# A change to a kernel

A Trainium2 kernel in raw Bass. Each change is traced through the code before it is run; then its result is given, and at the end why.

## The inputs

The reference program's inputs, by name, type and shape:

~~~text
x: float32 [8, 256, 512]
cond_2048: float32 [8, 512]
L0_cond_coupling: float32 [512, 512]
L0_cond_bias: float32 [512]
L0_ffn_gate_up_packed: int32 [2816, 64]
L0_ffn_gate_up_scales: float16 [4, 2816]
L0_ffn_down_packed: int32 [512, 176]
L0_ffn_down_scales: float16 [11, 512]
~~~

## The kernel

This version passes the check below. Parts that the changes do not touch are left out, as marked.

~~~python
from contextlib import ExitStack
import numpy as np
import concourse.bass as bass
from concourse import mybir
F32 = mybir.dt.float32
F16 = mybir.dt.float16
I32 = mybir.dt.int32
ALU = mybir.AluOpType
ACT = mybir.ActivationFunctionType
AX = mybir.AxisListType
B, T, N = 8, 256, 512
I = 1408
P = 128
KT = N // P
HC = KT // 2
HB = HC * B
STEPS = 16
BLOCKS = T // STEPS
STAGES = 4 * STEPS
HS = STEPS // 2
TOK = STEPS * B
UNITS = I // P
UW = 2 * KT * P + N
COPIES = 2
DT, EPSILON, ALPHA, BETA, CLAMP = 0.01, 0.08, 0.7, 0.8, 20.0
S = 65536.0
CH = DT / 2
AH = CH * EPSILON
COEF = [CH, 2 * CH, CH / 3]
STAGE_COEF = [0, 0, 1, 2]
def linear_parts():
    r, p, q1, q2, q3, q4, one = np.eye(7)
    a, b = AH, BETA
    p2 = p + a * (q1 + ALPHA * one - b * p)
    p3 = p + a * (q2 + ALPHA * one - b * p2)
    p4 = p + 2 * a * (q3 + ALPHA * one - b * p3)
    p_next = (-p + p2 + 2 * p3 + p4 + a * (q4 + ALPHA * one - b * p4)) / 3
    return np.stack([q1 + CH * (r - p), q1 + CH * (r - p2), q1 + 2 * CH * (r - p3),
                     (-q1 + q2 + 2 * q3 + q4 + CH * (r - p4)) / 3, p_next])
LINEAR = linear_parts()
ROWS = len(LINEAR)
SUM_R_PARTS = (ROWS - 1) * KT
BY_R, BY_P, BY_Q1, BY_Q2, BY_Q3, BY_Q4, BY_ONE = range(7)
CUBE = [-COEF[STAGE_COEF[i]] / (3 * S * S) for i in range(4)]
SHIFT = [(COEF[STAGE_COEF[i]] + LINEAR[i, BY_Q1 + i]) / CUBE[i] for i in range(4)]
W_SCALE = 64.0
H_SCALE = 2.0 ** -9
Y_SCALE = W_SCALE * H_SCALE
UNPACK_BUFS = 3
FP4_BITS = 2.0 ** 14
EPS = 1e-6
FFN_FIRST = 2
GU_PARTS = 4
DOWN_PARTS = 4
DOWN_LAG = 5
START_LATE = 4
CATCH_UP = 6
def ffn_schedule(late, catch_up):
    gate_ups = [(u, j) for u in range(UNITS) for j in range(2 * GU_PARTS * KT)]
    downs = [(u, j) for u in range(UNITS) for j in range(2 * DOWN_PARTS)]
    down_cost = N // 2 // P
    even = (len(gate_ups) + down_cost * (len(downs) - 2 * DOWN_PARTS)) / STAGES
    at, done, budget, s = {}, {}, 0.0, FFN_FIRST
    while gate_ups or downs:
# ... lines 65 to 80 left out
    def __init__(self, late, catch_up):
        self.pe, gate_up = ffn_schedule(late, catch_up)
        self.silu = {s + 1: u for u, s in gate_up.items()}
        self.h32 = {s + 2: u for u, s in gate_up.items()}
        self.hh = {s + 3: u for u, s in gate_up.items()}
        self.hl = {s + 4: u for u, s in gate_up.items()}
        self.norm_sum = max(self.pe) + 1
        self.norm_root = self.norm_sum + 1
        busy = set(self.h32) | set(self.hl) | {s + STAGES for s in (*self.h32, *self.hl)}
        free = [s for s in range(self.norm_sum + 3, 2 * STAGES) if s not in busy]
        self.norm_out = {s: n for n, s in enumerate(free[:KT])}
        self.end = max(self.norm_out) + 1
    def rest(self):
        return [{s: x for s, x in part.items() if s >= STAGES} for part in
                (self.pe, self.silu, self.h32, self.hh, self.hl)] + [self.norm_sum]
SCHEDULE = Schedule(0, 0)
FIRST_SCHEDULE = Schedule(START_LATE, CATCH_UP)
assert FIRST_SCHEDULE.rest() == SCHEDULE.rest()
assert UNITS % 2 == 1
class Signals:
    def __init__(self, new, tag, parity):
        self.parity = parity
        made = []
        def sem(name):
            made.append(new(f"{name}_{tag}"))
            return made[-1]
        self.q_ready = sem("q_ready")
        self.tanh_hi = sem("tanh_hi")
        self.tanh_32 = sem("tanh_32")
        self.tanh_lo = sem("tanh_lo")
        self.products = sem("products")
        self.squared = sem("squared")
        self.cubed = sem("cubed")
        self.local_in = sem("local_in")
        self.clipped = sem("clipped")
        self.linear0 = sem("linear0")
        self.pool_local = sem("pool_local")
        self.pool_link = sem("pool_link")
        self.p_ready = sem("p_ready")
        self.sum_r_ready = sem("sum_r_ready")
        self.drive_lo = sem("drive_lo")
        self.drive_hi = sem("drive_hi")
        self.xh_ready = sem("xh_ready")
        self.xl_ready = sem("xl_ready")
        self.gu_ready = sem("gu_ready")
        self.silu_ready = sem("silu_ready")
# ... lines 127 to 129 left out
        self.down_done = sem("down_done")
        self.sumsq_ready = sem("sumsq_ready")
        self.rinv_ready = sem("rinv_ready")
        self.out_ready = sem("out_ready")
        self.xres_in = sem("xres_in")
# ... lines 135 to 137 left out
def program(nc, x, drive, cond_t, coupling_t, bias_t, packed, scales, out):
    ctx = ExitStack()
    def sb(name, shape, dt=F32):
        return ctx.enter_context(nc.sbuf_tensor(name, shape, dt))
    def sem(name):
        return ctx.enter_context(nc.semaphore(name))
    with ctx:
        coup = sb("coup", [P, KT, N])
        wscan = sb("wscan", [P, 3, 2, KT, N], F16)
        hist = sb("hist", [P, KT, STEPS, B])
        q_raw = sb("q_raw", [P, KT, B])
        q_stage = [sb(f"q_stage{i}", [P, KT, B]) for i in (2, 3, 4)]
        p_state = sb("p_state", [P, KT, B])
        p_term = sb("p_term", [P, KT, B])
        p_sum = sb("p_sum", [P, KT, B])
        th = [sb(f"th{i}", [P, KT, 2, B], F16) for i in range(2)]
        t32 = sb("t32", [P, KT, B])
        q_sq = sb("q_sq", [P, KT, B])
        q_cub = sb("q_cub", [P, KT, B])
        by = {n: sb(f"by_{n}", [P, ROWS, KT, B]) for n in ("p", "q1", "q2", "q3")}
        constant = sb("constant", [P, ROWS, KT])
        term = sb("term", [P, ROWS, KT, B])
        sum_r = sb("sum_r", [P, STEPS, ROWS, KT, B])
        linear0 = sb("linear0", [P, KT, B])
        sum_p = sb("sum_p", [P, ROWS, KT, B])
        sum_q1 = sb("sum_q1", [P, ROWS, KT, B])
        sum_q2 = sb("sum_q2", [P, ROWS, KT, B])
        sum_q3 = sb("sum_q3", [P, ROWS, KT, B])
        bias = sb("bias", [P, KT])
        dr = sb("dr", [P, STEPS, KT, B])
        wffn = sb("wffn", [P, UNITS, 2, UW], F16)
        raw = [sb(f"raw{i}", [P, UW], I32) for i in range(UNPACK_BUFS)]
# ... lines 170 to 186 left out
        APART = 256
        scan_ps = ctx.enter_context(nc.psum_tensor("scan_ps", [P, 6 * APART], F32))
        gu_ps = [ctx.enter_context(nc.psum_tensor(f"gu_ps{i}", [P, 512], F32)) for i in range(2)]
        y_ps = [ctx.enter_context(nc.psum_tensor(f"y_ps{i}", [P, N], F32)) for i in range(2)]
        wide_prod, three = [], []
        for half in range(2):
# ... lines 193 to 196 left out
        local_ps = scan_ps[:, 2 * APART:4 * APART].rearrange("p (h r) -> p h r", h=2)[:, :, 0:HB]
        def halves(tile):
            return tile.rearrange("p (h c) b -> p h (c b)", h=2)
        scan_in = sem("scan_in")
# ... lines 201 to 213 left out
        def wait_unit(engine, name, f, g, u):
            if u >= 2:
                engine.wait_ge(name(f), u - 1)
            elif g:
                engine.wait_ge(name(g), UNITS - 1 + u)
        def gate_up(pe, f, g, u, j):
# ... lines 220 to 226 left out
            if u == 0 and half == 0 and which == 0:
                pe.wait_ge(f.xl_ready, kt + 1)
            i = nc.tensor.matmul(gu_ps[b][:, half * P:(half + 1) * P], wffn[:, u, part, col:col + P],
                                 tokens[f.parity][:, kt, :], start=(r == 0), stop=(r == GU_PARTS * KT - 1))
            if j == 2 * GU_PARTS * KT - 1:
                i.then_inc(f.gu_ready, 1)
        def down(pe, f, u, j):
            b = (u + f.parity) % 2
            if j == 0:
                pe.wait_ge(f.hl_ready, u + 1)
            which, half = divmod(j, 2)
            part, h = ((0, hh), (0, hl), (1, hh), (1, hl))[which]
            cols = slice(half * N // 2, (half + 1) * N // 2)
            i = nc.tensor.matmul(y_ps[f.parity][:, cols], h[b][:, :], wffn[:, u, part, 2 * KT * P:][:, cols],
                                 start=(u == 0 and j == 0), stop=(u == UNITS - 1 and which == DOWN_PARTS - 1),
                                 skip_group_check=True)
            if j == 2 * DOWN_PARTS - 1:
                i.then_inc(f.down_done, 1)
        def ffn_silu(act, f, g, u):
            b = (u + f.parity) % 2
            act.wait_ge(f.gu_ready, u + 1)
            wait_unit(act, lambda s: s.h32_ready, f, g, u)
            nc.scalar.activation(silu[b][:, :], gu_ps[b][:, 0:P], ACT.Silu,
                                 scale=1.0 / W_SCALE).then_inc(f.silu_ready, 1)
        def ffn_h32(dve, f, g, u):
            b = (u + f.parity) % 2
            dve.wait_ge(f.silu_ready, u + 1)
            wait_unit(dve, lambda s: s.hl_ready, f, g, u)
            nc.vector.scalar_tensor_tensor(h32[b][:, :], gu_ps[b][:, P:2 * P], H_SCALE / W_SCALE,
                                           silu[b][:, :], ALU.mult, ALU.mult).then_inc(f.h32_ready, 1)
        def ffn_hh(act, f, g, u):
            b = (u + f.parity) % 2
            act.wait_ge(f.h32_ready, u + 1)
            wait_unit(act, lambda s: s.down_done, f, g, u)
            nc.scalar.activation(hh[b][:, :], h32[b][:, :], ACT.Copy).then_inc(f.hh_ready, 1)
        def ffn_hl(dve, f, u):
            b = (u + f.parity) % 2
            dve.wait_ge(f.hh_ready, u + 1)
            nc.vector.tensor_tensor(hl[b][:, :], h32[b][:, :], hh[b][:, :], ALU.subtract).then_inc(f.hl_ready, 1)
        def hist_high(act, f, c):
            nc.scalar.activation(xh[f.parity][:, c, :], hist[:, c].rearrange("p t b -> p (t b)"), ACT.Copy,
                                 scale=1.0 / S).then_inc(f.xh_ready, 1)
        def hist_low(dve, f, c):
            dve.wait_ge(f.xh_ready, c + 1)
            nc.vector.scalar_tensor_tensor(xl[f.parity][:, c, :], hist[:, c].rearrange("p t b -> p (t b)"), 1.0 / S,
                                           xh[f.parity][:, c, :], ALU.mult, ALU.subtract).then_inc(f.xl_ready, 1)
        def norm_sum(act, f):
            act.wait_ge(f.down_done, UNITS)
            nc.scalar.activation(junk[:, :], y_ps[f.parity][:, :], ACT.Square,
                                 accum_out=sumsq[:, 0:1]).then_inc(f.sumsq_ready, 1)
        def norm_root(pool, f):
            pool.wait_ge(f.sumsq_ready, 1)
            nc.gpsimd.tensor_scalar(meansq[:, :], sumsq[:, :], 1.0 / N, EPS * Y_SCALE * Y_SCALE,
                                    ALU.mult, ALU.add).then_inc(f.rinv_ready, 1)
            pool.wait_ge(f.rinv_ready, 1)
            nc.gpsimd.tensor_tensor(rinv[:, :], meansq[:, :], mhalf[:, :], ALU.pow).then_inc(f.rinv_ready, 1)
        def norm_out(dve, f, n):
            if n == 0:
                dve.wait_ge(f.rinv_ready, 2)
                dve.wait_ge(f.xres_in, 16)
                dve.wait_ge(f.osb_free, 1)
            c = slice(n * P, (n + 1) * P)
            nc.vector.scalar_tensor_tensor(osb[:, c], y_ps[f.parity][:, c], rinv[:, 0:1], xres[:, c],
                                           ALU.mult, ALU.add).then_inc(f.out_ready, 1)
        def act_ffn(act, plan, f, g, s):
            if s in plan.silu:
                ffn_silu(act, f, g, plan.silu[s])
            if s in plan.hh:
                ffn_hh(act, f, g, plan.hh[s])
            if s == plan.norm_sum:
                norm_sum(act, f)
        def dve_ffn(dve, plan, f, g, s):
            if s in plan.h32:
                ffn_h32(dve, f, g, plan.h32[s])
            if s in plan.hl:
                ffn_hl(dve, f, plan.hl[s])
            if s in plan.norm_out:
                norm_out(dve, f, plan.norm_out[s])
        def pe_ffn(pe, plan, f, g, s):
            for kind, u, j in plan.pe.get(s, []):
                if kind == "gate_up":
                    gate_up(pe, f, g, u, j)
                else:
                    down(pe, f, u, j)
        def sum_drive(n, half, done):
            row, c = divmod(n, KT)
            steps = slice(half * HS, (half + 1) * HS)
            nc.scalar.activation(sum_r[:, steps, row, c, :], dr[:, steps, c, :], ACT.Identity,
                                 bias=constant[:, row, c:c + 1],
                                 scale=float(LINEAR[row, BY_R] * S)).then_inc(done, 1)
        def sp_store(sp, f, k):
            sp.wait_ge(f.out_ready, KT)
            sp.dma_start(x_rows(out, k), osb[:, :]).then_inc(stored, 16)
            sp.wait_ge(stored, 16)
            sp.sem_inc(stored, -16)
        def sp_residual(sp, f, k):
            sp.sem_inc(f.osb_free, 1)
            sp.dma_start(xres[:, :], x_rows(x, k)).then_inc(f.xres_in, 16)
        def x_rows(ap, k):
            return ap.rearrange("b (k t) n -> k t b n", t=STEPS)[k]
        with nc.Block() as block:
            @block.sync
            def _(sp):
                def load_unit(u):
                    b = u % UNPACK_BUFS
                    if u >= UNPACK_BUFS:
                        sp.wait_ge(dq_w32, u - UNPACK_BUFS + 1)
                    words = packed[u].unsqueeze(1)
                    sp.dma_start(raw[b][:, :], words.to_broadcast([P // 8, 8, UW])).then_inc(raw_in[b], 16)
                    sp.dma_start(sc[b][:, :], scales[u:u + 1, :].to_broadcast([P, UW])).then_inc(raw_in[b], 16)
                sp.dma_start(q_raw[:, :, :], cond_t).then_inc(scan_in, 16)
                sp.dma_start(bias[:, :], bias_t).then_inc(scan_in, 16)
                load_unit(0)
                for half in range(2):
                    sp.dma_start(dr[:, half * HS:(half + 1) * HS], drive[half]).then_inc(loaded, 16)
                load_unit(1)
                load_unit(2)
                sp.dma_start(coup[:, :, :], coupling_t).then_inc(coup_in, 16)
                for u in range(3, UNITS):
                    load_unit(u)
                sp.wait_ge(loaded, 32)
            @block.gpsimd
            def _(pool):
                nc.gpsimd.iota(shift[:, :], [[0, 1]], base=P - 1, channel_multiplier=-1).then_inc(iota_done, 1)
                for name, column in (("p", BY_P), ("q1", BY_Q1), ("q2", BY_Q2), ("q3", BY_Q3)):
                    for row in range(1, ROWS):
                        nc.gpsimd.memset(by[name][:, row], float(LINEAR[row, column]))
                nc.gpsimd.memset(mhalf[:, :], -0.5)
                for u in range(UNITS):
                    pool.wait_ge(dq_hi, u + 1)
                    nc.gpsimd.tensor_tensor(wffn[:, u, 1, :], w32[u % UNPACK_BUFS][:, :], wffn[:, u, 0, :],
                                            ALU.subtract).then_inc(dq_lo, 1)
            @block.scalar
            def _(act):
                nc.scalar.preload_act_table(ACT.Silu)
                act.wait_ge(loaded, 32)
                act.wait_ge(constants, ROWS)
                for n in range(SUM_R_PARTS):
                    sum_drive(n, 0, sums_set)
                for u in range(UNITS):
                    act.wait_ge(dq_w32, u + 1)
                    nc.scalar.activation(wffn[:, u, 0, :], w32[u % UNPACK_BUFS][:, :], ACT.Copy).then_inc(dq_hi, 1)
                    if u == 1:
                        act.wait_ge(coup_in, 16)
                        for n, coef in enumerate(COEF):
                            nc.scalar.activation(wscan[:, n, 0], coup[:, :, :], ACT.Copy,
                                                 scale=coef * S).then_inc(coup_hi, 1)
            @block.vector
            def _(dve):
                count = [0]
                def link(ins):
                    count[0] += 1
                    ins.then_inc(setup_link, 1)
                    dve.wait_ge(setup_link, count[0])
                dve.wait_ge(scan_in, 32)
                nc.vector.tensor_scalar(p_state[:, :, :], q_raw[:, :, :], S, None, ALU.mult)
                nc.vector.tensor_scalar(hist[:, :, STEPS - 1, :], q_raw[:, :, :], S, None, ALU.mult)
                for row in range(ROWS):
                    nc.vector.tensor_scalar(constant[:, row], bias[:, :], float(LINEAR[row, BY_R] * S),
                                            float(LINEAR[row, BY_ONE] * S), ALU.mult, ALU.add).then_inc(constants, 1)
                dve.wait_ge(constants, ROWS)
                for c in range(KT):
                    wide = constant[:, ROWS - 1, c:c + 1].unsqueeze(2).to_broadcast([P, STEPS, B])
                    nc.vector.tensor_copy(sum_r[:, :, ROWS - 1, c, :], wide)
                dve.wait_ge(iota_done, 1)
                link(nc.vector.tensor_scalar(shift[:, :], shift[:, :], 7, 2, ALU.bitwise_and,
                                             ALU.logical_shift_left))
                link(nc.vector.tensor_copy(q_raw[:, :, :], hist[:, :, STEPS - 1, :]))
                def unpack(u):
                    b = u % UNPACK_BUFS
                    bits = nib[u % 2]
                    dve.wait_ge(raw_in[b], 32 * (u // UNPACK_BUFS + 1))
                    link(nc.vector.tensor_scalar(bits[:, :], raw[b][:, :], shift[:, 0:1], -(1 << 28),
                                                 ALU.logical_shift_left, ALU.bitwise_and))
                    link(nc.vector.tensor_scalar(bits[:, :], bits[:, :], 3, 0x8E000000 - (1 << 32),
                                                 ALU.arith_shift_right, ALU.bitwise_and))
                    fp4 = bits[:, :].bitcast(F16).rearrange("p (n two) -> p n two", two=2)[:, :, 1]
                    if u >= UNPACK_BUFS:
                        dve.wait_ge(dq_lo, u - UNPACK_BUFS + 1)
                    nc.vector.scalar_tensor_tensor(w32[b][:, :], fp4, FP4_BITS * W_SCALE, sc[b][:, :],
                                                   ALU.mult, ALU.mult).then_inc(dq_w32, 1)
                for u in range(UNPACK_BUFS + 1):
                    unpack(u)
                dve.wait_ge(sums_set, SUM_R_PARTS)
                nc.vector.scalar_tensor_tensor(linear0[:, :, :], p_state[:, :, :], float(LINEAR[0, BY_P]),
                                               sum_r[:, 0, 0], ALU.mult, ALU.add)
                for n, coef in enumerate(COEF):
                    dve.wait_ge(coup_hi, n + 1)
                    nc.vector.scalar_tensor_tensor(wscan[:, n, 1], coup[:, :, :], coef * S, wscan[:, n, 0],
                                                   ALU.mult, ALU.subtract)
                for u in range(UNPACK_BUFS + 1, UNITS):
                    unpack(u)
        def jobs(now, before, ffn, rest, s):
            here = []
            if rest and STAGES + s < SCHEDULE.end:
                here.append((SCHEDULE, before, now, STAGES + s))
            if ffn:
                here.append((SCHEDULE, now, before, s) if rest else (FIRST_SCHEDULE, now, None, s))
            return here
        def sp_block(sp, k, now, before, ffn, rest):
            if before:
                sp.wait_ge(before.sum_r_ready, 2 * SUM_R_PARTS)
            sp.dma_start(dr[:, 0:HS], drive[2 * k + 2]).then_inc(now.drive_lo, 16)
            if rest:
                sp_store(sp, before, k - 2)
            if ffn:
                sp_residual(sp, now, k - 1)
            sp.wait_ge(now.sum_r_ready, SUM_R_PARTS)
            sp.dma_start(dr[:, HS:STEPS], drive[2 * k + 3]).then_inc(now.drive_hi, 16)
        def pe_block(pe, now, before, ffn, rest):
            def couple(s, part, k_half, n_half, tanh_parts=2):
# ... lines 438 to 450 left out
            for s in range(STAGES):
                pe.wait_ge(now.tanh_hi, 2 * s + 1)
                couple(s, 1, 0, 0, 1)
                if s:
                    pe.wait_ge(now.q_ready, 2 * s)
                elif before:
                    pe.wait_ge(before.q_ready, 2 * STAGES)
                couple(s, 1, 0, 1, 1)
                pe.wait_ge(now.tanh_hi, 2 * s + 2)
                couple(s, 1, 1, 0, 1)
                pe.wait_ge(now.tanh_lo, 2 * s + 1)
                couple(s, 0, 0, 0)
                couple(s, 0, 0, 1)
                pe.wait_ge(now.tanh_lo, 2 * s + 2)
                couple(s, 0, 1, 0).then_inc(now.products, 1)
                couple(s, 1, 1, 1)
# ... lines 467 to 469 left out
        def act_block(act, now, before, ffn, rest):
            for s in range(STAGES):
                q = q_raw if s % 4 == 0 else q_stage[s % 4 - 1]
                for half in range(2):
                    c = slice(half * HC, (half + 1) * HC)
                    if s:
                        act.wait_ge(now.q_ready, 2 * s - 1 + half)
                    elif before:
                        act.wait_ge(before.q_ready, 2 * STAGES - 1 + half)
                    nc.scalar.activation(th[s % 2][:, c, 0, :], q[:, c, :], ACT.Tanh,
                                         scale=1.0 / S).then_inc(now.tanh_hi, 1)
                    nc.scalar.activation(t32[:, c, :], q[:, c, :], ACT.Tanh,
                                         scale=1.0 / S).then_inc(now.tanh_32, 1)
                if ffn and s in (1, 2):
                    act.wait_ge(before.clipped, STEPS)
                    for c in range((s - 1) * HC, s * HC):
                        hist_high(act, now, c)
                if s == 1 and before:
                    act.wait_ge(before.drive_hi, 16)
                if s == 2 * SUM_R_PARTS:
                    act.wait_ge(now.drive_lo, 16)
                if s < 2 * SUM_R_PARTS and s % 2 == 1:
                    sum_drive(s // 2, 1, now.sum_r_ready)
                if s >= 2 * SUM_R_PARTS and s % 2 == 0:
                    sum_drive(s // 2 - SUM_R_PARTS, 0, now.sum_r_ready)
                for job in jobs(now, before, ffn, rest, s):
                    act_ffn(act, *job)
        def dve_block(dve, now, before, ffn, rest):
            linear = [linear0[:, :, :], sum_q1[:, 1], sum_q2[:, 2], sum_q3[:, 3]]
            for s in range(STAGES):
                t, i = divmod(s, 4)
                q = hist[:, :, (t - 1) % STEPS, :] if i == 0 else q_stage[i - 1][:, :, :]
                q_next = q_raw if i == 3 else q_stage[i]
                def square():
                    if i:
                        dve.wait_ge(now.q_ready, 2 * s)
                    elif t:
                        dve.wait_ge(now.clipped, t)
                    elif before:
                        dve.wait_ge(before.clipped, STEPS)
                    nc.vector.tensor_tensor(q_sq[:, :, :], q, q, ALU.mult).then_inc(now.squared, 1)
                def cube():
                    dve.wait_ge(now.squared, s + 1)
                    nc.vector.scalar_tensor_tensor(q_cub[:, :, :], q_sq[:, :, :], SHIFT[i], q,
                                                   ALU.add, ALU.mult).then_inc(now.cubed, 1)
                def low_part(half):
                    c = slice(half * HC, (half + 1) * HC)
                    dve.wait_ge(now.tanh_32, 2 * s + 1 + half)
                    nc.vector.tensor_tensor(th[s % 2][:, c, 1, :], t32[:, c, :], th[s % 2][:, c, 0, :],
                                            ALU.subtract).then_inc(now.tanh_lo, 1)
                if i:
                    square()
                    low_part(0)
                    cube()
                    low_part(1)
                else:
                    low_part(0)
                    square()
                    low_part(1)
                    cube()
                dve.wait_ge(now.cubed, s + 1)
                if i:
                    dve.wait_ge(now.pool_local, 3 * t + i)
                elif t:
                    dve.wait_ge(now.linear0, t)
                elif before:
                    dve.wait_ge(before.linear0, STEPS)
                nc.vector.scalar_tensor_tensor(local_ps, halves(q_cub[:, :, :]), CUBE[i], halves(linear[i]),
                                               ALU.mult, ALU.add).then_inc(now.local_in, 1)
                for job in jobs(now, before, ffn, rest, s):
                    dve_ffn(dve, *job)
                if ffn and s in (1, 2):
                    for c in range((s - 1) * HC, s * HC):
                        hist_low(dve, now, c)
                for half in range(2):
                    if half == 0 and i == 0:
                        dve.wait_ge(now.local_in, s + 1)
                    dve.wait_ge(now.products, 2 * s + 1 + half)
                    if half == 0 and i:
                        dve.wait_ge(now.local_in, s + 1)
                    nc.vector.tensor_reduce(q_next[:, half * HC:(half + 1) * HC, :], three[half], AX.X,
                                            ALU.add).then_inc(now.q_ready, 1)
                if i == 3:
                    dve.wait_ge(now.p_ready, t + 1)
                    if t + 1 == HS:
                        dve.wait_ge(now.sum_r_ready, SUM_R_PARTS)
                    if t + 1 == STEPS:
                        dve.wait_ge(now.sum_r_ready, 2 * SUM_R_PARTS)
                    nc.vector.scalar_tensor_tensor(linear0[:, :, :], p_state[:, :, :], float(LINEAR[0, BY_P]),
                                                   sum_r[:, (t + 1) % STEPS, 0], ALU.mult,
                                                   ALU.add).then_inc(now.linear0, 1)
                    dve.wait_ge(now.q_ready, 2 * s + 2)
                    if ffn and t == 0:
                        dve.wait_ge(now.xl_ready, KT)
                    nc.vector.tensor_scalar(hist[:, :, t, :], q_raw[:, :, :], -CLAMP * S, CLAMP * S,
                                            ALU.max, ALU.min).then_inc(now.clipped, 1)
        def pool_block(pool, now, before, ffn, rest):
            links, locals_done = [0], [0]
            def link(ins):
                links[0] += 1
                ins.then_inc(now.pool_link, 1)
                pool.wait_ge(now.pool_link, links[0])
            def to_dve(ins):
                locals_done[0] += 1
                ins.then_inc(now.pool_local, 1)
                pool.wait_ge(now.pool_local, locals_done[0])
            def add_times(to, x, name, base, first, signal):
                rows = slice(first, ROWS)
                wide = x.unsqueeze(1).to_broadcast([P, ROWS - first, KT, B])
                link(nc.gpsimd.tensor_tensor(term[:, rows], wide, by[name][:, rows], ALU.mult))
                signal(nc.gpsimd.tensor_tensor(to[:, rows], term[:, rows], base[:, rows], ALU.add))
            def ffn_part(s):
                for plan, f, _, at in jobs(now, before, ffn, rest, s):
                    if at == plan.norm_root:
                        norm_root(pool, f)
            for t in range(STEPS):
                if t == 0 and before:
                    pool.wait_ge(before.sum_r_ready, 2 * SUM_R_PARTS)
                if t == HS:
                    pool.wait_ge(now.sum_r_ready, SUM_R_PARTS)
                add_times(sum_p, p_state[:, :, :], "p", sum_r[:, t], 1, link)
                ffn_part(4 * t)
                if t:
                    pool.wait_ge(now.clipped, t)
                elif before:
                    pool.wait_ge(before.clipped, STEPS)
                add_times(sum_q1, hist[:, :, (t - 1) % STEPS, :], "q1", sum_p, 1, to_dve)
                ffn_part(4 * t + 1)
                pool.wait_ge(now.q_ready, 8 * t + 2)
                add_times(sum_q2, q_stage[0][:, :, :], "q2", sum_q1, 2, to_dve)
                ffn_part(4 * t + 2)
                pool.wait_ge(now.q_ready, 8 * t + 4)
                add_times(sum_q3, q_stage[1][:, :, :], "q3", sum_q2, 3, to_dve)
                ffn_part(4 * t + 3)
                pool.wait_ge(now.q_ready, 8 * t + 6)
                link(nc.gpsimd.tensor_scalar(p_term[:, :, :], q_stage[2][:, :, :], float(LINEAR[4, BY_Q4]), None,
                                             ALU.mult))
                link(nc.gpsimd.tensor_tensor(p_sum[:, :, :], p_term[:, :, :], sum_q3[:, 4], ALU.add))
                nc.gpsimd.tensor_scalar(p_state[:, :, :], p_sum[:, :, :], -CLAMP * S, CLAMP * S,
                                        ALU.max, ALU.min).then_inc(now.p_ready, 1)
                pool.wait_ge(now.p_ready, t + 1)
                if t == HS and before:
                    pool.wait_ge(now.xres_in, 16)
                    pool.wait_ge(now.down_done, 2)
                    pool.wait_ge(now.drive_lo, 16)
                    if rest:
                        pool.wait_ge(before.out_ready, KT)
                    nc.gpsimd.sem_clear(before.range)
        def sp_tail(sp, now, before):
            sp_store(sp, before, BLOCKS - 2)
            sp_residual(sp, now, BLOCKS - 1)
            sp_store(sp, now, BLOCKS - 1)
            sp.wait_ge(before.drive_hi, 16)
        def pe_tail(pe, now, before):
            for s in range(STAGES, SCHEDULE.end):
                pe_ffn(pe, SCHEDULE, before, now, s)
            for s in range(SCHEDULE.end):
                pe_ffn(pe, SCHEDULE, now, before, s)
        def act_tail(act, now, before):
            act.wait_ge(before.clipped, STEPS)
            for c in range(KT):
                hist_high(act, now, c)
            for s in range(STAGES, SCHEDULE.end):
                act_ffn(act, SCHEDULE, before, now, s)
            for s in range(SCHEDULE.end):
                act_ffn(act, SCHEDULE, now, before, s)
        def dve_tail(dve, now, before):
            for c in range(KT):
                hist_low(dve, now, c)
            for s in range(STAGES, SCHEDULE.end):
                dve_ffn(dve, SCHEDULE, before, now, s)
            for s in range(SCHEDULE.end):
                dve_ffn(dve, SCHEDULE, now, before, s)
        def pool_tail(pool, now, before):
            norm_root(pool, before)
            norm_root(pool, now)
# ... lines 646 to 648 left out
            def _(sp):
                sp_block(sp, 0, even, None, ffn=False, rest=False)
                sp_block(sp, 1, odd, even, ffn=True, rest=False)
                with sp.Fori(1, BLOCKS // 2) as pair:
                    sp_block(sp, 2 * pair, even, odd, ffn=True, rest=True)
                    sp_block(sp, 2 * pair + 1, odd, even, ffn=True, rest=True)
                sp_tail(sp, even, odd)
            @block.tensor
            def _(pe):
                pe_block(pe, even, None, ffn=False, rest=False)
                pe_block(pe, odd, even, ffn=True, rest=False)
                with pe.Fori(1, BLOCKS // 2):
                    pe_block(pe, even, odd, ffn=True, rest=True)
                    pe_block(pe, odd, even, ffn=True, rest=True)
                pe_tail(pe, even, odd)
            @block.scalar
            def _(act):
                act_block(act, even, None, ffn=False, rest=False)
                act_block(act, odd, even, ffn=True, rest=False)
                with act.Fori(1, BLOCKS // 2):
                    act_block(act, even, odd, ffn=True, rest=True)
                    act_block(act, odd, even, ffn=True, rest=True)
                act_tail(act, even, odd)
            @block.vector
            def _(dve):
                dve_block(dve, even, None, ffn=False, rest=False)
                dve_block(dve, odd, even, ffn=True, rest=False)
                with dve.Fori(1, BLOCKS // 2):
                    dve_block(dve, even, odd, ffn=True, rest=True)
                    dve_block(dve, odd, even, ffn=True, rest=True)
                dve_tail(dve, even, odd)
            @block.gpsimd
            def _(pool):
                pool_block(pool, even, None, ffn=False, rest=False)
                pool_block(pool, odd, even, ffn=True, rest=False)
                with pool.Fori(1, BLOCKS // 2):
                    pool_block(pool, even, odd, ffn=True, rest=True)
                    pool_block(pool, odd, even, ffn=True, rest=True)
                pool_tail(pool, even, odd)
def kernel(x, cond_2048, L0_cond_coupling, L0_cond_bias, L0_ffn_gate_up_packed, L0_ffn_gate_up_scales,
# ... lines 689 to 710 left out
    args = [nc.dram_tensor(name, a.shape, mybir.dt.from_np(a.dtype), kind="ExternalInput").ap()
            for name, a in arrays.items()]
    out = nc.dram_tensor("out", (B, T, N), F32, kind="ExternalOutput").ap()
# ... lines 714 to 717 left out
~~~

## The check

Each version is built for the chip and then run in the instruction-level simulator with its race detector on. The run must end, and the outputs must be finite and agree with the reference within bounds. A version can fail by a data race, a semaphore race, a deadlock, NaN or inf, wrong values, a read of memory that it has not written, or a refusal by the build. The simulator fills memory that was never written with NaN and refuses most reads of bytes that still belong to an earlier tile.

## Change 1, to the kernel above

~~~diff
--- before.py
+++ after.py
@@ -37,10 +37,22 @@
     p_next = (-p + p2 + 2 * p3 + p4 + a * (q4 + ALPHA * one - b * p4)) / 3
     return np.stack([q1 + CH * (r - p), q1 + CH * (r - p2), q1 + 2 * CH * (r - p3),
                      (-q1 + q2 + 2 * q3 + q4 + CH * (r - p4)) / 3, p_next])
-LINEAR = linear_parts()
-ROWS = len(LINEAR)
-SUM_R_PARTS = (ROWS - 1) * KT
 BY_R, BY_P, BY_Q1, BY_Q2, BY_Q3, BY_Q4, BY_ONE = range(7)
+P_SHIFT = ALPHA / BETA
+def shifted_parts():
+    linear = linear_parts()
+    linear[:, BY_ONE] += linear[:, BY_P] * P_SHIFT
+    linear[-1, BY_ONE] -= P_SHIFT
+    assert abs(linear[-1, BY_ONE]) < 1e-12 and linear[-1, BY_R] == 0
+    return linear
+LINEAR = shifted_parts()
+ROWS = len(LINEAR) - 1
+SUM_R_PARTS = ROWS * KT
+BY_OWN = [float(x) for x in LINEAR[-1]]
+P_UNIT = BY_OWN[BY_Q4]
+P_ROW = [float(LINEAR[i, BY_P] * P_UNIT) for i in range(ROWS)]
+P_SUM = [BY_OWN[BY_P] * P_UNIT / BY_OWN[BY_Q1], BY_OWN[BY_Q1] / BY_OWN[BY_Q2],
+         BY_OWN[BY_Q2] / BY_OWN[BY_Q3], BY_OWN[BY_Q3] / BY_OWN[BY_Q4]]
 CUBE = [-COEF[STAGE_COEF[i]] / (3 * S * S) for i in range(4)]
 SHIFT = [(COEF[STAGE_COEF[i]] + LINEAR[i, BY_Q1 + i]) / CUBE[i] for i in range(4)]
 W_SCALE = 64.0
@@ -49,6 +61,7 @@
 UNPACK_BUFS = 3
 FP4_BITS = 2.0 ** 14
 EPS = 1e-6
+LOCALS = STEPS * 27
 FFN_FIRST = 2
 GU_PARTS = 4
 DOWN_PARTS = 4
@@ -109,14 +122,8 @@
         self.tanh_32 = sem("tanh_32")
         self.tanh_lo = sem("tanh_lo")
         self.products = sem("products")
-        self.squared = sem("squared")
-        self.cubed = sem("cubed")
-        self.local_in = sem("local_in")
+        self.local = sem("local")
         self.clipped = sem("clipped")
-        self.linear0 = sem("linear0")
-        self.pool_local = sem("pool_local")
-        self.pool_link = sem("pool_link")
-        self.p_ready = sem("p_ready")
         self.sum_r_ready = sem("sum_r_ready")
         self.drive_lo = sem("drive_lo")
         self.drive_hi = sem("drive_hi")
@@ -148,21 +155,17 @@
         q_raw = sb("q_raw", [P, KT, B])
         q_stage = [sb(f"q_stage{i}", [P, KT, B]) for i in (2, 3, 4)]
         p_state = sb("p_state", [P, KT, B])
-        p_term = sb("p_term", [P, KT, B])
-        p_sum = sb("p_sum", [P, KT, B])
+        p_part = [sb(f"p_part{i}", [P, KT, B]) for i in range(4)]
         th = [sb(f"th{i}", [P, KT, 2, B], F16) for i in range(2)]
         t32 = sb("t32", [P, KT, B])
         q_sq = sb("q_sq", [P, KT, B])
         q_cub = sb("q_cub", [P, KT, B])
-        by = {n: sb(f"by_{n}", [P, ROWS, KT, B]) for n in ("p", "q1", "q2", "q3")}
         constant = sb("constant", [P, ROWS, KT])
-        term = sb("term", [P, ROWS, KT, B])
         sum_r = sb("sum_r", [P, STEPS, ROWS, KT, B])
-        linear0 = sb("linear0", [P, KT, B])
-        sum_p = sb("sum_p", [P, ROWS, KT, B])
-        sum_q1 = sb("sum_q1", [P, ROWS, KT, B])
-        sum_q2 = sb("sum_q2", [P, ROWS, KT, B])
-        sum_q3 = sb("sum_q3", [P, ROWS, KT, B])
+        with_p = [sb(f"with_p{i}", [P, KT, B]) for i in range(ROWS)]
+        with_q1 = [sb(f"with_q1_{i}", [P, KT, B]) for i in (1, 2, 3)]
+        with_q2 = [sb(f"with_q2_{i}", [P, KT, B]) for i in (2, 3)]
+        with_q3 = sb("with_q3", [P, KT, B])
         bias = sb("bias", [P, KT])
         dr = sb("dr", [P, STEPS, KT, B])
         wffn = sb("wffn", [P, UNITS, 2, UW], F16)
@@ -348,9 +351,6 @@
             @block.gpsimd
             def _(pool):
                 nc.gpsimd.iota(shift[:, :], [[0, 1]], base=P - 1, channel_multiplier=-1).then_inc(iota_done, 1)
-                for name, column in (("p", BY_P), ("q1", BY_Q1), ("q2", BY_Q2), ("q3", BY_Q3)):
-                    for row in range(1, ROWS):
-                        nc.gpsimd.memset(by[name][:, row], float(LINEAR[row, column]))
                 nc.gpsimd.memset(mhalf[:, :], -0.5)
                 for u in range(UNITS):
                     pool.wait_ge(dq_hi, u + 1)
@@ -379,15 +379,12 @@
                     ins.then_inc(setup_link, 1)
                     dve.wait_ge(setup_link, count[0])
                 dve.wait_ge(scan_in, 32)
-                nc.vector.tensor_scalar(p_state[:, :, :], q_raw[:, :, :], S, None, ALU.mult)
+                nc.vector.tensor_scalar(p_state[:, :, :], q_raw[:, :, :], -P_SHIFT, S / P_UNIT, ALU.add, ALU.mult)
                 nc.vector.tensor_scalar(hist[:, :, STEPS - 1, :], q_raw[:, :, :], S, None, ALU.mult)
                 for row in range(ROWS):
                     nc.vector.tensor_scalar(constant[:, row], bias[:, :], float(LINEAR[row, BY_R] * S),
                                             float(LINEAR[row, BY_ONE] * S), ALU.mult, ALU.add).then_inc(constants, 1)
                 dve.wait_ge(constants, ROWS)
-                for c in range(KT):
-                    wide = constant[:, ROWS - 1, c:c + 1].unsqueeze(2).to_broadcast([P, STEPS, B])
-                    nc.vector.tensor_copy(sum_r[:, :, ROWS - 1, c, :], wide)
                 dve.wait_ge(iota_done, 1)
                 link(nc.vector.tensor_scalar(shift[:, :], shift[:, :], 7, 2, ALU.bitwise_and,
                                              ALU.logical_shift_left))
@@ -408,8 +405,9 @@
                 for u in range(UNPACK_BUFS + 1):
                     unpack(u)
                 dve.wait_ge(sums_set, SUM_R_PARTS)
-                nc.vector.scalar_tensor_tensor(linear0[:, :, :], p_state[:, :, :], float(LINEAR[0, BY_P]),
-                                               sum_r[:, 0, 0], ALU.mult, ALU.add)
+                for row in (0, 1):
+                    nc.vector.scalar_tensor_tensor(with_p[row][:, :, :], p_state[:, :, :], P_ROW[row],
+                                                   sum_r[:, 0, row], ALU.mult, ALU.add)
                 for n, coef in enumerate(COEF):
                     dve.wait_ge(coup_hi, n + 1)
                     nc.vector.scalar_tensor_tensor(wscan[:, n, 1], coup[:, :, :], coef * S, wscan[:, n, 0],
@@ -495,126 +493,139 @@
                 for job in jobs(now, before, ffn, rest, s):
                     act_ffn(act, *job)
         def dve_block(dve, now, before, ffn, rest):
-            linear = [linear0[:, :, :], sum_q1[:, 1], sum_q2[:, 2], sum_q3[:, 3]]
-            for s in range(STAGES):
-                t, i = divmod(s, 4)
-                q = hist[:, :, (t - 1) % STEPS, :] if i == 0 else q_stage[i - 1][:, :, :]
+            linear = [with_p[0], with_q1[0], with_q2[0], with_q3]
+            count = [0]
+            def local(ins):
+                count[0] += 1
+                ins.then_inc(now.local, 1)
+                return count[0]
+            def add(to, x, factor, base):
+                return local(nc.vector.scalar_tensor_tensor(to, x, factor, base, ALU.mult, ALU.add))
+            def low_part(s, half):
+                c = slice(half * HC, (half + 1) * HC)
+                dve.wait_ge(now.tanh_32, 2 * s + 1 + half)
+                nc.vector.tensor_tensor(th[s % 2][:, c, 1, :], t32[:, c, :], th[s % 2][:, c, 0, :],
+                                        ALU.subtract).then_inc(now.tanh_lo, 1)
+            def square(q):
+                return local(nc.vector.tensor_tensor(q_sq[:, :, :], q, q, ALU.mult))
+            def cube(i, q):
+                return local(nc.vector.scalar_tensor_tensor(q_cub[:, :, :], q_sq[:, :, :], SHIFT[i], q,
+                                                            ALU.add, ALU.mult))
+            def cube_in(i):
+                return local(nc.vector.scalar_tensor_tensor(local_ps, halves(q_cub[:, :, :]), CUBE[i],
+                                                            halves(linear[i][:, :, :]), ALU.mult, ALU.add))
+            def add_p(row, step):
+                return add(with_p[row][:, :, :], p_state[:, :, :], P_ROW[row], sum_r[:, step % STEPS, row])
+            def finish(s):
+                i = s % 4
                 q_next = q_raw if i == 3 else q_stage[i]
-                def square():
-                    if i:
-                        dve.wait_ge(now.q_ready, 2 * s)
-                    elif t:
-                        dve.wait_ge(now.clipped, t)
-                    elif before:
-                        dve.wait_ge(before.clipped, STEPS)
-                    nc.vector.tensor_tensor(q_sq[:, :, :], q, q, ALU.mult).then_inc(now.squared, 1)
-                def cube():
-                    dve.wait_ge(now.squared, s + 1)
-                    nc.vector.scalar_tensor_tensor(q_cub[:, :, :], q_sq[:, :, :], SHIFT[i], q,
-                                                   ALU.add, ALU.mult).then_inc(now.cubed, 1)
-                def low_part(half):
-                    c = slice(half * HC, (half + 1) * HC)
-                    dve.wait_ge(now.tanh_32, 2 * s + 1 + half)
-                    nc.vector.tensor_tensor(th[s % 2][:, c, 1, :], t32[:, c, :], th[s % 2][:, c, 0, :],
-                                            ALU.subtract).then_inc(now.tanh_lo, 1)
-                if i:
-                    square()
-                    low_part(0)
-                    cube()
-                    low_part(1)
-                else:
-                    low_part(0)
-                    square()
-                    low_part(1)
-                    cube()
-                dve.wait_ge(now.cubed, s + 1)
-                if i:
-                    dve.wait_ge(now.pool_local, 3 * t + i)
-                elif t:
-                    dve.wait_ge(now.linear0, t)
-                elif before:
-                    dve.wait_ge(before.linear0, STEPS)
-                nc.vector.scalar_tensor_tensor(local_ps, halves(q_cub[:, :, :]), CUBE[i], halves(linear[i]),
-                                               ALU.mult, ALU.add).then_inc(now.local_in, 1)
                 for job in jobs(now, before, ffn, rest, s):
                     dve_ffn(dve, *job)
                 if ffn and s in (1, 2):
                     for c in range((s - 1) * HC, s * HC):
                         hist_low(dve, now, c)
+                dve.wait_ge(now.local, in_psum)
                 for half in range(2):
-                    if half == 0 and i == 0:
-                        dve.wait_ge(now.local_in, s + 1)
                     dve.wait_ge(now.products, 2 * s + 1 + half)
-                    if half == 0 and i:
-                        dve.wait_ge(now.local_in, s + 1)
                     nc.vector.tensor_reduce(q_next[:, half * HC:(half + 1) * HC, :], three[half], AX.X,
                                             ALU.add).then_inc(now.q_ready, 1)
-                if i == 3:
-                    dve.wait_ge(now.p_ready, t + 1)
-                    if t + 1 == HS:
-                        dve.wait_ge(now.sum_r_ready, SUM_R_PARTS)
-                    if t + 1 == STEPS:
-                        dve.wait_ge(now.sum_r_ready, 2 * SUM_R_PARTS)
-                    nc.vector.scalar_tensor_tensor(linear0[:, :, :], p_state[:, :, :], float(LINEAR[0, BY_P]),
-                                                   sum_r[:, (t + 1) % STEPS, 0], ALU.mult,
-                                                   ALU.add).then_inc(now.linear0, 1)
-                    dve.wait_ge(now.q_ready, 2 * s + 2)
-                    if ffn and t == 0:
-                        dve.wait_ge(now.xl_ready, KT)
-                    nc.vector.tensor_scalar(hist[:, :, t, :], q_raw[:, :, :], -CLAMP * S, CLAMP * S,
-                                            ALU.max, ALU.min).then_inc(now.clipped, 1)
+            for t in range(STEPS):
+                q1 = hist[:, :, (t - 1) % STEPS, :]
+                q2, q3, q4 = (x[:, :, :] for x in q_stage)
+                s = 4 * t
+                if t == 0 and before:
+                    dve.wait_ge(before.local, LOCALS)
+                if t == HS:
+                    dve.wait_ge(now.sum_r_ready, SUM_R_PARTS)
+                add_p(2, t)
+                low_part(s, 0)
+                if t:
+                    dve.wait_ge(now.clipped, t)
+                elif before:
+                    dve.wait_ge(before.clipped, STEPS)
+                squared = square(q1)
+                low_part(s, 1)
+                add_p(3, t)
+                dve.wait_ge(now.local, squared)
+                cubed = cube(0, q1)
+                add(with_q1[0][:, :, :], q1, float(LINEAR[1, BY_Q1]), with_p[1][:, :, :])
+                dve.wait_ge(now.local, cubed)
+                in_psum = cube_in(0)
+                finish(s)
+                s = 4 * t + 1
+                dve.wait_ge(now.q_ready, 2 * s)
+                squared = square(q2)
+                add(with_q1[1][:, :, :], q1, float(LINEAR[2, BY_Q1]), with_p[2][:, :, :])
+                dve.wait_ge(now.local, squared)
+                cubed = cube(1, q2)
+                low_part(s, 0)
+                dve.wait_ge(now.local, cubed)
+                in_psum = cube_in(1)
+                low_part(s, 1)
+                p1 = add(p_part[0][:, :, :], p_state[:, :, :], P_SUM[0], q1)
+                add(with_q1[2][:, :, :], q1, float(LINEAR[3, BY_Q1]), with_p[3][:, :, :])
+                add(with_q2[0][:, :, :], q2, float(LINEAR[2, BY_Q2]), with_q1[1][:, :, :])
+                finish(s)
+                s = 4 * t + 2
+                dve.wait_ge(now.q_ready, 2 * s)
+                squared = square(q3)
+                p2 = add(p_part[1][:, :, :], p_part[0][:, :, :], P_SUM[1], q2)
+                dve.wait_ge(now.local, squared)
+                cubed = cube(2, q3)
+                low_part(s, 0)
+                dve.wait_ge(now.local, cubed)
+                in_psum = cube_in(2)
+                low_part(s, 1)
+                added = add(with_q2[1][:, :, :], q2, float(LINEAR[3, BY_Q2]), with_q1[2][:, :, :])
+                p3 = add(p_part[2][:, :, :], p_part[1][:, :, :], P_SUM[2], q3)
+                dve.wait_ge(now.local, added)
+                add(with_q3[:, :, :], q3, float(LINEAR[3, BY_Q3]), with_q2[1][:, :, :])
+                finish(s)
+                s = 4 * t + 3
+                dve.wait_ge(now.q_ready, 2 * s)
+                squared = square(q4)
+                p4 = add(p_part[3][:, :, :], p_part[2][:, :, :], P_SUM[3], q4)
+                dve.wait_ge(now.local, squared)
+                cubed = cube(3, q4)
+                low_part(s, 0)
+                dve.wait_ge(now.local, p4)
+                p_next = local(nc.vector.tensor_scalar(p_state[:, :, :], p_part[3][:, :, :],
+                                                       (-CLAMP - P_SHIFT) * S / P_UNIT, (CLAMP - P_SHIFT) * S / P_UNIT,
+                                                       ALU.max, ALU.min))
+                dve.wait_ge(now.local, cubed)
+                in_psum = cube_in(3)
+                low_part(s, 1)
+                dve.wait_ge(now.local, p_next)
+                if t + 1 == HS:
+                    dve.wait_ge(now.sum_r_ready, KT)
+                if t + 1 == STEPS:
+                    dve.wait_ge(now.sum_r_ready, SUM_R_PARTS + KT)
+                add_p(0, t + 1)
+                finish(s)
+                if t + 1 == HS:
+                    dve.wait_ge(now.sum_r_ready, 2 * KT)
+                if t + 1 == STEPS:
+                    dve.wait_ge(now.sum_r_ready, 2 * SUM_R_PARTS)
+                add_p(1, t + 1)
+                dve.wait_ge(now.q_ready, 2 * s + 2)
+                if ffn and t == 0:
+                    dve.wait_ge(now.xl_ready, KT)
+                nc.vector.tensor_scalar(hist[:, :, t, :], q_raw[:, :, :], -CLAMP * S, CLAMP * S,
+                                        ALU.max, ALU.min).then_inc(now.clipped, 1)
+            assert count[0] == LOCALS
         def pool_block(pool, now, before, ffn, rest):
-            links, locals_done = [0], [0]
-            def link(ins):
-                links[0] += 1
-                ins.then_inc(now.pool_link, 1)
-                pool.wait_ge(now.pool_link, links[0])
-            def to_dve(ins):
-                locals_done[0] += 1
-                ins.then_inc(now.pool_local, 1)
-                pool.wait_ge(now.pool_local, locals_done[0])
-            def add_times(to, x, name, base, first, signal):
-                rows = slice(first, ROWS)
-                wide = x.unsqueeze(1).to_broadcast([P, ROWS - first, KT, B])
-                link(nc.gpsimd.tensor_tensor(term[:, rows], wide, by[name][:, rows], ALU.mult))
-                signal(nc.gpsimd.tensor_tensor(to[:, rows], term[:, rows], base[:, rows], ALU.add))
-            def ffn_part(s):
+            for s in range(STAGES):
                 for plan, f, _, at in jobs(now, before, ffn, rest, s):
                     if at == plan.norm_root:
                         norm_root(pool, f)
-            for t in range(STEPS):
-                if t == 0 and before:
-                    pool.wait_ge(before.sum_r_ready, 2 * SUM_R_PARTS)
-                if t == HS:
-                    pool.wait_ge(now.sum_r_ready, SUM_R_PARTS)
-                add_times(sum_p, p_state[:, :, :], "p", sum_r[:, t], 1, link)
-                ffn_part(4 * t)
-                if t:
-                    pool.wait_ge(now.clipped, t)
-                elif before:
-                    pool.wait_ge(before.clipped, STEPS)
-                add_times(sum_q1, hist[:, :, (t - 1) % STEPS, :], "q1", sum_p, 1, to_dve)
-                ffn_part(4 * t + 1)
-                pool.wait_ge(now.q_ready, 8 * t + 2)
-                add_times(sum_q2, q_stage[0][:, :, :], "q2", sum_q1, 2, to_dve)
-                ffn_part(4 * t + 2)
-                pool.wait_ge(now.q_ready, 8 * t + 4)
-                add_times(sum_q3, q_stage[1][:, :, :], "q3", sum_q2, 3, to_dve)
-                ffn_part(4 * t + 3)
-                pool.wait_ge(now.q_ready, 8 * t + 6)
-                link(nc.gpsimd.tensor_scalar(p_term[:, :, :], q_stage[2][:, :, :], float(LINEAR[4, BY_Q4]), None,
-                                             ALU.mult))
-                link(nc.gpsimd.tensor_tensor(p_sum[:, :, :], p_term[:, :, :], sum_q3[:, 4], ALU.add))
-                nc.gpsimd.tensor_scalar(p_state[:, :, :], p_sum[:, :, :], -CLAMP * S, CLAMP * S,
-                                        ALU.max, ALU.min).then_inc(now.p_ready, 1)
-                pool.wait_ge(now.p_ready, t + 1)
-                if t == HS and before:
-                    pool.wait_ge(now.xres_in, 16)
-                    pool.wait_ge(now.down_done, 2)
-                    pool.wait_ge(now.drive_lo, 16)
-                    if rest:
-                        pool.wait_ge(before.out_ready, KT)
-                    nc.gpsimd.sem_clear(before.range)
+            if before:
+                pool.wait_ge(now.clipped, HS)
+                pool.wait_ge(now.xres_in, 16)
+                pool.wait_ge(now.down_done, 2)
+                pool.wait_ge(now.drive_lo, 16)
+                if rest:
+                    pool.wait_ge(before.out_ready, KT)
+                nc.gpsimd.sem_clear(before.range)
         def sp_tail(sp, now, before):
             sp_store(sp, before, BLOCKS - 2)
             sp_residual(sp, now, BLOCKS - 1)
~~~

### Trace

1. The diff in order.
 - Constants: `LINEAR = shifted_parts()`, `ROWS` 5 to 4, `SUM_R_PARTS = ROWS * KT` (still 16), new `P_UNIT`, `P_ROW`, `P_SUM`, `LOCALS = STEPS * 27`.
 - Signals: eight names removed, among them `linear0`, `pool_local`, `pool_link` and `p_ready`; one `local` added.
 - Buffers: `by`, `term` and `sum_*` go; `p_part`, `with_p`, `with_q1`, `with_q2` and `with_q3` come.
 - Setup: Pool memsets go; `p_state` scaled and shifted; `with_p[0]` and `with_p[1]` seeded.
 - `dve_block`: takes over the linear sums and the p update.
 - `pool_block`: keeps only `norm_root` and the `sem_clear`, now at its end.

2. Values. The state held is (p - P_SHIFT)·S/P_UNIT, and setup computes (q + -P_SHIFT)·S/P_UNIT, which agrees. The chain gives part0 = p·P_SUM[0] + q1, and three further factors turn it into (bp·P_UNIT·p + b1·q1 + b2·q2 + b3·q3 + b4·q4)/b4, the next p in units of P_UNIT = b4. `linear[:, BY_ONE] += linear[:, BY_P] * P_SHIFT` pays for the shift, and the clamp bounds shift alike. Arithmetic holds.

3. `assert count[0] == LOCALS`. Per step: stage 0 has add_p(2), square, add_p(3), cube, with_q1[0], cube_in = 6. Stage 1 has square, with_q1[1], cube, cube_in, p1, with_q1[2], with_q2[0] = 7, total 13. Stage 2 has square, p2, cube, cube_in, added, p3, with_q3 = 7, total 20. Stage 3 has square, p4, cube, p_next, cube_in, add_p(0), add_p(1) = 7, total 27. The assertion is met at 432.

4. Are the DVE read-after-writes covered? The Trainium skill says that the engine's drain does not make such a read safe, so each needs a wait.
 - t=0, no `before`: `with_p[0]` and `with_p[1]` come from setup, `with_p[2]` and `with_p[3]` are counts 1 and 3. `cube(0)` waits for 2, `cube_in(0)` for 4, `finish(0)` for 6.
 - Stage 1: with_q1[1] (8) reads `with_p[2]` after the wait for 6; with_q2[0] (13) reads count 8 after the wait for 9.
 - Stage 2: p2 reads `p_part[0]` (11) after `q_ready` of a later instruction on the same FIFO queue. p3 reads count 15 after the wait for 16; with_q3 waits for `added`.
 - Stage 3: p4 reads count 19 behind `q_ready`; p_next waits for p4; `add_p(0, t + 1)` waits for p_next.
 - Middle and last t: `add_p(1)` is count 27 of the step before, and `cube(0)` waits for 27t+2 before with_q1[0]. Across blocks `dve.wait_ge(before.local, LOCALS)` covers it.
 These data reads close.

5. Are `sum_r` rows written before they are read? `sum_drive` runs n = 0..15, row = n // 4. At t=7, row 0 waits for KT = 4, row 1 for 8; at t=8 rows 2 and 3 wait for 16. At t=15 the waits are 20 and then 32. ACT makes increment 4 at s=7, 16 at s=31, 20 at s=38 and 32 at s=62, each before the DVE needs it at s=31, 32, 63. In the other direction, ACT overwrites half 0 from s=32 after `q_ready` 63 at least, while step 7 was last read at s=28. No cycle and no overwrite.

6. Other shared memory. `low_part(s, 1)` still precedes `finish(s)`, and ACT rewrites `t32` only behind `q_ready`. `local_ps` keeps its place and its writer. PSUM and SBUF operands of the new `scalar_tensor_tensor` calls are legal for the DVE, with at most the output in PSUM. Pool no longer reads `hist` or `q_stage`, so no new reader appears. `couple` and the three lines after it are left out, untouched by the diff.

7. What orders `sem_clear(before.range)` after the old users? Pool first waits for `now.clipped` 8, so DVE is past its `before` waits at t=0, and ACT, whose tanh fed s=31, is past `before.drive_hi` at s=1. `now.xres_in`, `now.down_done`, `now.drive_lo` and `before.out_ready` cover SP, the first FFN units and the old FFN. That side closes.

8. What orders the clear before the new users? Block 1 runs with now=odd, before=even, and Pool clears even's range. Block 2, the first loop trip, runs `act_block(act, even, odd, ...)`, whose first tanh does `.then_inc(now.tanh_hi, 1)` on even. That increment must come after the clear. In the old code DVE waited on Pool each step: `dve.wait_ge(now.p_ready, t + 1)` and `dve.wait_ge(now.pool_local, 3 * t + i)`. Pool issued the clear at t == HS, so its p_ready 10 (t=9) came behind the clear, DVE waited for it, and everything in the next block hung on that DVE. Those waits are all removed.

9. Does any remaining wait stand in? Pool's remaining increments are in `norm_root`, on `f.rinv_ready`. `norm_root = norm_sum + 1`, and norm_sum follows the last PE work. The assertion on `FIRST_SCHEDULE.rest()` and `jobs` with `STAGES + s` place it in the following block, ahead of that block's clear in Pool's program. For block 1 (`rest=False`) Pool does no `norm_root`: its body is waits, then the clear. The clear itself increments nothing shown. So between Pool's clear of even and block 2's first increments no signal leaves Pool. ACT in block 2 waits for `before.q_ready` (odd, from DVE), SP for `before.sum_r_ready` (odd, from ACT), and neither chain passes through Pool.

10. Followed through: after block 0, even holds tanh_hi 128, q_ready 128, local 432, clipped 16. In block 2 PE's `pe.wait_ge(now.tanh_hi, 1)` would be met by the stale 128 if the clear were late, and a late clear would erase fresh increments. On an ordinary schedule the clear comes mid-block 1, so values may come out right, but nothing orders it. Later trips are the same: Pool's `norm_root` for `before` precedes that trip's clear, so `rinv_ready` reaching DVE proves only the previous clear. The loop edge is a `Fori` per engine with no printed barrier, and the boundary from block 1 to 2 comes before any edge.

11. Forecast. Setup, block 0 and block 1 hold on the printed lines: no data race, no stuck wait, no changed value. The fault is the clear of even's semaphores in block 1, unordered with block 2's increments and waits on those same semaphores. A race detector working from ordering should meet it on any schedule, while stale values or a hang need a slow Pool. The left-out lines could hide a wait on Pool, though the diff does not touch them and they could not name a removed semaphore. A semaphore race is expected.

Verdict before the run: it fails with a semaphore race (chance of passing: 8 in 100).

### Result

The version failed with a semaphore race.

~~~text
SemaphoreRace: SP (I-302) increments semaphore 123:drive_lo_even from 0 to 16 but is not ordered after Pool (I-19121), which cleared it: on hardware the increment may land before that and be discarded.
~~~

## Trying a fix

Steps 8 to 10 found this. Pool I-19121 is a `sem_clear(before.range)` that clears even; SP I-302 brings `drive_lo_even` from 0 to 16 by the `now.drive_lo` load. Pool must signal after each clear, and DVE must wait before it releases the next block.

~~~diff
--- before.py
+++ after.py
@@ -124,4 +124,5 @@
         self.products = sem("products")
         self.local = sem("local")
+        self.cleared = sem("cleared")
         self.clipped = sem("clipped")
         self.sum_r_ready = sem("sum_r_ready")
@@ -538,4 +539,6 @@
                 if t == HS:
                     dve.wait_ge(now.sum_r_ready, SUM_R_PARTS)
+                if t == STEPS - 1 and before:
+                    dve.wait_ge(now.cleared, 1)
                 add_p(2, t)
                 low_part(s, 0)
@@ -627,4 +630,5 @@
                     pool.wait_ge(before.out_ready, KT)
                 nc.gpsimd.sem_clear(before.range)
+                pool.sem_inc(now.cleared, 1)
         def sp_tail(sp, now, before):
             sp_store(sp, before, BLOCKS - 2)
~~~

DVE waits at s=60, so `q_ready` from 121 on follows the clear. ACT's sums at s=62, SP's next load, PE and the tails follow from there. Pool's own waits need nothing after that point, so no cycle is expected. The new name is cleared one block later, after `clipped` 8. The risks are `pool.sem_inc` as a form and order edges in left-out lines. Chance of passing: 82 in 100.

The patched version passed the check.

The pass confirms that the signal behind the clear closes the reported race; the three hunks were tested only together, and the patched version was not run on a chip. It cures the fault. That the range which a later block clears also holds the new `cleared` rests on left-out lines, where `range` is set. DVE's step 15 now waits for Pool's clear, and the change's move of the sums to DVE stays. "DVE must wait" is too strong: ACT could take the wait before its last `sum_drive` and `tanh_hi`.

## Why change 1 failed

The deciding rule, that an increment meant to survive a clear of the same semaphore must be ordered after that clear, comes from the message, which says that hardware may discard the increment. Before the change, the later waits of DVE on `p_ready` and `pool_local` carried the clear to the other engines. The Trainium skill's overview states that engines are independent and synchronise only through semaphores, so a chip is exposed if Pool is late (not run).

The trace in hindsight. The forecast was right, and steps 8 and 9 decided it. Step 9 also named SP's chain through `before.sum_r_ready`.

Step 5 holds in its counts: 4 at s=7, 16 at s=31, 20 at s=38, 32 at s=62.

Step 1 is wrong in "eight names removed": the diff removes seven from `Signals` (`squared`, `cubed`, `local_in`, `linear0`, `pool_local`, `pool_link`, `p_ready`). Its "`sum_*` go" is too wide, since `sum_r` stays, and so is "Pool memsets go", since the memset of `mhalf` stays. None of these bears on the forecast. Step 6 left `couple` unseen. The patched version settles the data reads for the simulator only.

To carry over. When a change removes an engine's per-step signals, check what still orders that engine's semaphore clear before the next increments of the cleared semaphores, on every engine that makes them.
